# A change to a kernel

A Trainium2 kernel in raw Bass. Each change is traced through the code before it is run; then its result is given, and at the end why.

## The inputs

From the reference program:

~~~python
kernel_name = 'mk_seq_postln_d1_jaxref_r4_642d9f'
_drawn_inputs = setup_inputs
def setup_inputs(seed: int=0):
    np.random.seed(seed)
    _w = jnp.asarray
    def _L0_attn_setup():
        import jax, jax.numpy as jnp
        import numpy as np
        B, T, C, H = (4, 1024, 512, 16)
        Dh = C // H
        def _feature_map(x):
            return jax.nn.elu(x) + 1.0
        key = jax.random.key(seed)
        ks = jax.random.split(key, 7)
        s = 0.02
        return {'x': jax.random.normal(ks[0], (B, T, C), dtype=jnp.float32), 'cos': jax.random.uniform(ks[1], (T, Dh), dtype=jnp.float32), 'sin': jax.random.uniform(ks[2], (T, Dh), dtype=jnp.float32), 'Wq': jax.random.normal(ks[3], (C, C), dtype=jnp.float32) * s, 'Wk': jax.random.normal(ks[4], (C, C), dtype=jnp.float32) * s, 'Wv': jax.random.normal(ks[5], (C, C), dtype=jnp.float32) * s, 'Wo': jax.random.normal(ks[6], (C, C), dtype=jnp.float32) * s}
    _L0_attn_in = _L0_attn_setup()
    def _L0_ffn_setup():
        import jax, jax.numpy as jnp
        import numpy as np
        B, S, D, E, TOPK = (4, 512, 512, 8, 2)
        key = jax.random.key(seed)
        k1, k2, k3 = jax.random.split(key, 3)
        x = jax.random.normal(k1, (B, S, D), dtype=jnp.float32)
        gate_w = jax.random.normal(k2, (E, D), dtype=jnp.float32) * 0.02
        expert_w = jax.random.normal(k3, (E, D, D), dtype=jnp.float32) / np.sqrt(D)
        expert_b = jnp.zeros((E, D), dtype=jnp.float32)
        return {'x': x, 'gate_w': gate_w, 'expert_w': expert_w, 'expert_b': expert_b}
    _L0_ffn_in = _L0_ffn_setup()
    _d = {'L0_attn_x': _L0_attn_in['x'], 'L0_attn_cos': _L0_attn_in['cos'], 'L0_attn_sin': _L0_attn_in['sin'], 'L0_attn_Wq': _L0_attn_in['Wq'], 'L0_attn_Wk': _L0_attn_in['Wk'], 'L0_attn_Wv': _L0_attn_in['Wv'], 'L0_attn_Wo': _L0_attn_in['Wo'], 'L0_ffn_gate_w': _L0_ffn_in['gate_w'], 'L0_ffn_expert_w': _L0_ffn_in['expert_w'], 'L0_ffn_expert_b': _L0_ffn_in['expert_b']}
    _x0 = _d['L0_attn_x']
    _d['L0_attn_x'] = jax.random.normal(jax.random.fold_in(jax.random.key(seed), 1), (4, 512, 512), dtype=_x0.dtype)
    del _x0
    return _d
def setup_inputs(seed=0):
    import zlib
    import numpy as np
    out = dict(_drawn_inputs(seed))
    spreads = {'L0_ffn_expert_b': (0.0, 0.1)}
    factors = {'L0_attn_Wq': 6.525, 'L0_attn_Wk': 3.951}
    for name, (base, spread) in spreads.items():
        noise = np.random.default_rng([zlib.crc32(name.encode()), seed]).standard_normal(out[name].shape)
        drawn = base * np.exp(spread * noise) if base else spread * noise
        out[name] = jnp.asarray(drawn.astype(out[name].dtype))
    for name, factor in factors.items():
        out[name] = (out[name] * factor).astype(out[name].dtype)
    return out
~~~

## The kernel

This version passes the check below. Parts that the changes do not touch are left out, as marked.

~~~python
from contextlib import ExitStack
import concourse.bass as bass
from concourse import mybir
F32 = mybir.dt.float32
F32R = mybir.dt.float32r
I32 = mybir.dt.int32
ALU = mybir.AluOpType
ACT = mybir.ActivationFunctionType
AX_X = mybir.AxisListType.X
ds = bass.ds
P = 128
N_EXPERTS, N_TOKENS, TOP = 8, 2048, 2
# ... lines 13 to 18 stand in the diff
for _n, _w in _widths:
    COL[_n] = slice(C_END, C_END + _w)
    C_END += _w
NB, TPB = 4, 4
NT = NB * TPB
# ... lines 24 to 27 left out
CHUNKS = [_mixed] * (NB - 1) + [_last]
# ... lines 29 to 41 stand in the diff
            [("wo", c, 1), ("out", c, 2), ("xt", c, 0), ("en", d, 0)],
            [("nx", c, 1), ("tr", c, 2), ("lg", c, 0), ("en", d, 1)],
            [("wo", c, 2), ("out", c, 3), ("xt", c, 1), ("en", d, 2)],
# ... lines 45 to 51 stand in the diff
            kvs = {("K", 0): (c, 3), ("K", 1): (b, 0), ("K", 2): (b, 1), ("K", 3): (b, 2), ("Q", 0): (b, 3)}
# ... lines 53 to 57 left out
            if b == 2 and chunk[0] == "Q":
                e, k = chunk[1] // 2, chunk[1] % 2 * 2
                todo += [(n, e, k + i) for i in range(2) for n in ("eh", "el")]
# ... lines 61 to 76 stand in the diff
    HG = P // DH
    E = N_EXPERTS
    GW = P + 2
# ... lines 80 to 90 stand in the diff
        def sem(name):
            return ctx.enter_context(nc.semaphore(name))
        acc = sb("acc", [P, NT, C])
        rowT_hi = sb("rowT_hi", [P, 2, KC, P], F32R)
        rowT_lo = sb("rowT_lo", [P, 2, KC, P], F32R)
# ... lines 96 to 121 stand in the diff
        first = sb("first", [P, E])
        skip = sb("skip", [P, E])
        with ExitStack() as early:
# ... lines 125 to 138 left out
            kvbd = sb("kvbd", [P, KC, OW], F32, early)
# ... lines 140 to 153 stand in the diff
        bias_lo = sb("bias_lo", [P, C])
# ... lines 155 to 168 stand in the diff
        rank = cst[:, COL["RANK"]].rearrange("p (t e) -> p t e", e=E)
        ebase = cst[:, COL["EBASE"]].rearrange("p (t e) -> p t e", e=E)
        ps = ctx.enter_context(nc.psum_tensor("ps", [P, 8, C], F32))
        B_WO, B_KV, B_OUT, B_X1 = 2, 3, 5, 7
# ... lines 173 to 178 stand in the diff
            return 0 if m >= NT - TPB and m % 2 else B_OUT
# ... lines 180 to 182 left out
        cst_in, gate_in, x_in, bias_in = sem("cst_in"), sem("gate_in"), sem("x_in"), sem("bias_in")
# ... lines 184 to 197 stand in the diff
        ew_ready = sem("ew_ready")
        gate_hi_ready, gate_ready = sem("gate_hi_ready"), sem("gate_ready")
        proj_done, exp_done, kq_taken, kq_ready = sem("proj_done"), sem("exp_done"), sem("kq_taken"), sem("kq_ready")
        v_ready, kv_done, kvbd_ready = sem("v_ready"), sem("kv_done"), sem("kvbd_ready")
        out_done, den_ready, z_ready, attn_ready = sem("out_done"), sem("den_ready"), sem("z_ready"), sem("attn_ready")
        tr_done, attnT_hi_ready, attnT_ready = sem("tr_done"), sem("attnT_hi_ready"), sem("attnT_ready")
        wo_done, h_ready = sem("wo_done"), sem("h_ready")
        stats_ready, mv_ready, var_ready = sem("stats_ready"), sem("mv_ready"), sem("var_ready")
        rstd_ready, norm_ready, x1_ready = sem("rstd_ready"), sem("norm_ready"), sem("x1_ready")
# ... lines 207 to 218 stand in the diff
        def projected(b, kind, i):
            return NCH * b + CHUNKS[b].index((kind, i)) + 1
        def at_least(eng, semaphore, value):
            if value > 0:
                eng.wait_ge(semaphore, value)
# ... lines 224 to 230 left out
        def _(sp):
# ... lines 232 to 244 left out
                load_xT(0, i)
# ... lines 246 to 253 stand in the diff
                if name == "x":
                    load_xT(b, i)
                if name == "nx":
                    m = TPB * b + i
                    sp.wait_ge(x1_ready, m + 1)
# ... lines 259 to 269 left out
            sp.wait_ge(scattered, 16 * TOP * NT)
            def load_slots(s, q):
                if not isinstance(s, int) or s >= 2:
                    sp.wait_ge(slot_in_done[q], (s - q) * 8)
                row = sp.value_load(plan[0:1, 1, s:s + 1] if isinstance(s, int) else plan[0:1, 1, ds(s, 1)],
# ... lines 275 to 322 stand in the diff
                if name == "en":
                    enter(TPB * b + i)
# ... lines 325 to 359 stand in the diff
                tok = slice(i * P, (i + 1) * P)
# ... lines 361 to 372 left out
            def exp_of(b, kind, i):
# ... lines 374 to 376 left out
                nc.scalar.activation(exp_sb[:, n % 2, :], ps[:, at % 2, :], ACT.Exp).then_inc(exp_done, 1)
            def take_v(b, i):
                at = CHUNKS[b].index(("V", i))
                act.wait_ge(proj_done, projected(b, "V", i))
                act.wait_ge(zeroed, 2)
# ... lines 382 to 387 stand in the diff
                nc.scalar.copy(attnT_hi[:, :, :], ps[:, out_bank(m), :].rearrange("p (k t) -> p k t", k=KC))\
# ... lines 389 to 397 left out
            for name, b, i in TODO:
# ... lines 399 to 408 left out
                    expert_high(b, i)
# ... lines 410 to 418 stand in the diff
                    nc.scalar.copy(rowT_hi[:, m % 2, :, :], ps[:, B_X1, :].rearrange("p (k t) -> p k t", k=KC))\
                        .then_inc(x1T_hi_ready, 1)
                elif name == "gt" and i == 1:
                    act.wait_ge(diff_ready, b + 1)
                    nc.scalar.activation(g2[:, :], diff[:, :], ACT.Exp).then_inc(expd_ready, 1)
# ... lines 424 to 429 left out
            nc.scalar.copy(gT[:, :, :], ps[:, 5, :].rearrange("p (q t) -> p q t", q=NT // 4)).then_inc(gT_ready, 1)
            def row_high(s, q):
                act.wait_ge(rowtr_done, s + 1)
                if not isinstance(s, int) or s >= 2:
# ... lines 434 to 452 stand in the diff
            def link(ins):
                steps[0] += 1
                ins.then_inc(step, 1)
                dve.wait_ge(step, steps[0])
# ... lines 457 to 488 left out
            def take_out(m):
# ... lines 490 to 497 left out
                for c in range(2):
                    half = slice(c * 2 * P, (c + 1) * 2 * P)
                    nc.vector.tensor_tensor(
# ... lines 501 to 503 left out
                        .to_broadcast([P, 2, HG, DH]), ALU.mult).then_inc(attn_ready, 1)
            def attnT_low(m):
                dve.wait_ge(attnT_hi_ready, m + 1)
# ... lines 507 to 577 stand in the diff
            split_w(0, w_hl[:, 0], w_raw[0])
# ... lines 579 to 585 left out
            for name, b, i in TODO:
# ... lines 587 to 609 left out
                elif name == "lg":
                    dve.wait_ge(logits_done, m + 1)
                    nc.vector.tensor_reduce(logit[:, i, :], ps[:, B_X1, 0:2 * E].rearrange("p (a e) -> p e a", a=2),
                                            AX_X, ALU.add).then_inc(logits_read, 1)
                elif name == "gt":
# ... lines 615 to 621 stand in the diff
            link(nc.vector.tensor_tensor(before[:, :, :], tiles[:, :].unsqueeze(1).to_broadcast([P, E, E]),
# ... lines 623 to 642 left out
            for q in (2, 3):
                nc.vector.tensor_tensor(gate4[:, :, q * E:(q + 1) * E], gates[:, :, :],
                                        gate4[:, :, 0:E].bitcast(F32), ALU.subtract).then_inc(gate4_ready, 1)
# ... lines 646 to 648 left out
            def row_low(s, q):
# ... lines 650 to 663 stand in the diff
            link(nc.vector.tensor_scalar(bias_rows[:, :], bias_lo[:, :], is_lo, None, ALU.mult))
# ... lines 665 to 667 left out
            dve.wait_ge(x1_stored, 16 * NT)
            for t in range(NT):
                dve.wait_ge(bias_done, t + 1)
# ... lines 671 to 705 stand in the diff
                for k in range(KC):
# ... lines 707 to 710 left out
                    last = nc.tensor.matmul(bank, lhs_lo(k), rhs_hi(k), start=False, stop=(k == KC - 1))
# ... lines 712 to 769 left out
                      3 * KC if m == 0 else None).then_inc(wo_done, 1)
            def turn_x1(m):
                pe.wait_ge(x1_ready, m + 1)
                at_least(pe, logits_read, m)
                at_least(pe, place_read, m // TPB)
                for k in range(KC):
                    last = nc.tensor.transpose(ps[:, B_X1, k * P:(k + 1) * P], acc[:, m, k * P:(k + 1) * P], ident)
                last.then_inc(x1tr_done, 1)
            def logits(m):
                pe.wait_ge(x1T_ready, m + 1)
                to = ps[:, B_X1, 0:2 * E]
                for k in range(KC):
                    nc.tensor.matmul(to, rowT_hi[:, m % 2, k, :], gate_hl[:, k, :], start=(k == 0), stop=False)
# ... lines 783 to 794 stand in the diff
# ... lines 795 to 816 left out
            for q in range(NT // 4):
                last = nc.tensor.transpose(ps[:, 5, q * P:(q + 1) * P],
                                           gate4[:, 4 * q:4 * q + 4, :].rearrange("p t r -> p (t r)").bitcast(F32),
# ... lines 820 to 830 stand in the diff
                                  min_val=0, max_val=E - 1)
                pe.wait_ge(ew_ready, e * KC + KC)
                pe.wait_ge(rowT_ready, s + 1)
                if not isinstance(s, int) or s >= 2:
                    pe.wait_ge(y_used, s - 1)
                three(ps[:, q, :], lambda k: rowT_hi[:, q, k, :], lambda k: rowT_lo[:, q, k, :],
                      lambda k: ew[:, ds(e, 1), HIP, k, :], lambda k: ew[:, ds(e, 1), LOP, k, :]).then_inc(y_done, 1)
            pe.wait_ge(bias_ready, 1)
            pe.wait_ge(gT_ready, 1)
            for t in range(NT):
                at_least(pe, bias_used, t - 3)
                here = slice(t % 4 * 32, t % 4 * 32 + 32)
# ... lines 843 to 864 stand in the diff
# ... lines 865 to 867 left out
    B, T, C = x.shape
    rows = np.ascontiguousarray(x.reshape(B * T, C))
# ... lines 870 to 872 left out
    E = N_EXPERTS
    part, f32 = np.arange(P), np.float32
    consts = np.zeros((P, C_END), f32)
# ... lines 876 to 878 left out
    consts[:, COL["RANK"]] = np.tile(np.arange(E, 0, -1), 4)
    consts[:, COL["EBASE"]] = np.tile(np.arange(E) * REGION, 4)
# ... lines 881 to 883 left out
# ... lines 884 to 889 stand in the diff
        "wkT": by_block(L0_attn_Wk), "wvT": by_block(L0_attn_Wv),
        "wqT": by_block(L0_attn_Wq), "woT": by_block(L0_attn_Wo),
# ... lines 892 to 901 stand in the diff
    r = run_bass_kernel_spmd(nc, [arrays], core_ids=[0])
    return r.results[0]["out"].reshape(B, T, C)
~~~

## The check

Each version is built for the chip and then run in the instruction-level simulator with its race detector on. The run must end, and the outputs must be finite and agree with the reference within bounds. A version can fail by a data race, a semaphore race, a deadlock, NaN or inf, wrong values, a read of memory that it has not written, or a refusal by the build. The simulator fills memory that was never written with NaN and refuses most reads of bytes that still belong to an earlier tile.

## Change 1, to the kernel above

~~~diff
--- before.py
+++ after.py
@@ -13,6 +13,7 @@
 NS = TOP * N_TOKENS // P + N_EXPERTS - 1
 REGION = N_TOKENS
 TABLE = N_EXPERTS * REGION + N_EXPERTS * P
+ENTRY = 3
 _widths = [("IDENT", P), ("TRI", P), ("ONES", P), ("RANK", 4 * N_EXPERTS), ("EBASE", 4 * N_EXPERTS),
            ("BEFORE", N_EXPERTS ** 2), ("SLOT", NS), ("SLOTROW", NS), ("HI", 1), ("LO", 1), ("HALF", 2)]
 COL, C_END = {}, 0
@@ -29,13 +30,14 @@
 NCH = len(_mixed)
 KQ = [[c for c in chunks if c[0] != "V"] for chunks in CHUNKS]
 NKQ = len(KQ[0])
+GROUPS = [(0, 4), (4, 8), (8, 12), (12, 15), (15, 16)]
 def schedule():
     todo = []
     for b in range(NB):
         c, n, d = b - 1, b + 1, b - 2
         after = [
-            [("out", c, 0), ("gt", d, 0)],
-            [("gt", d, 1)],
+            [("lg", d, 3), ("gt", d, 0)],
+            [("out", c, 0), ("gt", d, 1)],
             [("tr", c, 0), ("gt", d, 2)],
             [("wo", c, 0), ("out", c, 1), ("rt", d, 0)],
             [("nx", c, 0), ("tr", c, 1)],
@@ -45,7 +47,7 @@
             [("nx", c, 2), ("tr", c, 3), ("lg", c, 1), ("en", d, 3)],
             [("wo", c, 3), ("xt", c, 2), ("x", n, 0)],
             [("nx", c, 3), ("lg", c, 2), ("x", n, 1), ("x", n, 2)],
-            [("xt", c, 3), ("x", n, 3), ("lg", c, 3)],
+            [("xt", c, 3), ("x", n, 3)],
         ]
         for chunk, steps in zip(CHUNKS[b], after):
             todo.append((chunk[0], b, chunk[1]))
@@ -61,16 +63,21 @@
     c, d = NB - 1, NB - 2
     def we(e, k):
         return [("eh", e, k), ("el", e, k)]
-    todo += [("out", c, 0), ("out", c, 1), ("gt", d, 0), ("tr", c, 0), ("tr", c, 1), ("wo", c, 0), ("gt", d, 1),
-             ("nx", c, 0), ("wo", c, 1), ("out", c, 2), ("gt", d, 2), ("rt", d, 0), ("tr", c, 2), ("xt", c, 0),
-             ("nx", c, 1), ("en", d, 0)] + we(2, 0) + we(2, 1) + [
-             ("wo", c, 2), ("out", c, 3), ("tr", c, 3), ("lg", c, 0), ("xt", c, 1), ("nx", c, 2), ("en", d, 1)] + \
-        we(2, 2) + we(2, 3) + [
-             ("wo", c, 3), ("lg", c, 1)] + we(3, 0) + we(3, 1) + [("xt", c, 2), ("nx", c, 3), ("lg", c, 2)] + \
-        we(3, 2) + we(3, 3) + [("xt", c, 3), ("en", d, 2), ("en", d, 3), ("lg", c, 3)] + [
-             ("gt", c, 0), ("gt", c, 1), ("gt", c, 2), ("rt", c, 0)] + [("en", c, t) for t in range(TPB)]
+    todo.remove(("wo", d, 3))
+    todo.remove(("nx", d, 3))
+    todo.remove(("xt", d, 3))
+    todo += [("out", c, 0), ("out", c, 1), ("wo", d, 3), ("tr", c, 0), ("tr", c, 1), ("nx", d, 3), ("wo", c, 0),
+             ("xt", d, 3), ("nx", c, 0), ("out", c, 2), ("lg", d, 3), ("wo", c, 1), ("gt", d, 0), ("tr", c, 2),
+             ("xt", c, 0), ("nx", c, 1)] + we(2, 0) + we(2, 1) + [
+             ("out", c, 3), ("gt", d, 1), ("wo", c, 2), ("tr", c, 3), ("lg", c, 0), ("xt", c, 1), ("nx", c, 2),
+             ("gt", d, 2)] + we(2, 2) + we(2, 3) + [
+             ("wo", c, 3), ("lg", c, 1), ("rt", d, 0), ("xt", c, 2)] + we(3, 0) + [
+             ("en", d, 0), ("lg", c, 2), ("gt", c, 0), ("nx", c, 3), ("gt", c, 1), ("xt", c, 3)] + we(3, 1) + [
+             ("gt", c, 2), ("en", d, 1), ("lg", c, 3), ("en", d, 2), ("en", d, 3), ("rt", c, 0)] + [
+             ("en", c, t) for t in range(3)] + [("gt", c + 1, t) for t in range(3)] + [("rt", c + 1, 0), ("en", c, 3)]
+    todo += we(3, 2) + we(3, 3)
     return todo
-def build(nc, x, xT, wkT, wvT, wqT, woT, gateT, expert_w, expert_b, consts, token_ids, out):
+def build(nc, x, xT, wkT, wvT, wqT, woT, gateT, expert_w, expert_b, consts, no_entries, entries, out):
     C = x.shape[-1]
     KC = C // P
     NH, DH = 16, 32
@@ -80,11 +87,12 @@
     OW = P + HG
     EPS = 1e-5
     HIP, LOP = 0, 1
+    RING = 4
     TODO = schedule()
     assert x.shape[0] == N_TOKENS == NT * P and expert_w.shape[0] == E and KC == 4
     x1_rows = nc.dram_tensor("x1_rows", (N_TOKENS, C), F32, kind="Internal").ap()
-    y_rows = nc.dram_tensor("y_rows", (NS * P, C), F32, kind="Internal").ap()
-    table = nc.dram_tensor("table", (TABLE, 2), I32, kind="Internal").ap()
+    y_rows = nc.dram_tensor("y_rows", (TOP * N_TOKENS + TABLE, C), F32, kind="Internal").ap()
+    table = nc.dram_tensor("table", (TABLE, ENTRY), I32, kind="Internal").ap()
     with ExitStack() as ctx:
         def sb(name, shape, dt=F32, stack=ctx):
             return stack.enter_context(nc.sbuf_tensor(name, shape, dt))
@@ -96,26 +104,26 @@
         gate_raw = sb("gate_raw", [P, KC, E])
         gate_hl = sb("gate_hl", [P, KC, 2 * E], F32R)
         cst = sb("cst", [P, C_END])
-        ids = sb("ids", [P, NT], I32)
         stats = sb("stats", [P, 6])
-        mv = sb("mv", [P, 2])
-        var_eps = sb("var_eps", [P, 1])
-        rstd = sb("rstd", [P, 1])
-        nbias = sb("nbias", [P, 1])
+        mv = sb("mv", [P, 2, 2])
+        var_eps = sb("var_eps", [P, 2])
+        rstd = sb("rstd", [P, 2])
+        nbias = sb("nbias", [P, 2])
         logit = sb("logit", [P, TPB, E])
         work = sb("work", [P, NT, E])
+        at1 = sb("at1", [P, TPB, E])
+        at2 = sb("at2", [P, TPB, E])
         one1 = sb("one1", [P, NT, E])
         one2 = sb("one2", [P, NT, E])
         chosen = sb("chosen", [P, NT, E])
         earlier = sb("earlier", [P, NT + 1, E])
-        place = sb("place", [P, NT, E])
         top1 = sb("top1", [P, TPB])
         top2 = sb("top2", [P, TPB])
-        pick = sb("pick", [P, NT])
+        pick = sb("pick", [P, TOP, TPB])
         diff = sb("diff", [P, TPB])
         g1 = sb("g1", [P, TPB])
         g2 = sb("g2", [P, TPB])
-        entry = sb("entry", [P, NT, TOP, 2], I32)
+        entry = sb("entry", [P, NT, TOP, ENTRY], I32)
         entry_at = sb("entry_at", [P, TOP, NT], I32)
         tiles_i = sb("tiles_i", [P, E], I32)
         tiles = sb("tiles", [P, E])
@@ -140,14 +148,15 @@
             attn = sb("attn", [P, 2, C], F32, early)
             attnT_hi = sb("attnT_hi", [P, KC, P], F32R, early)
             attnT_lo = sb("attnT_lo", [P, KC, P], F32R, early)
-            zeros = sb("zeros", [P, TABLE * 2 // P], I32, early)
             den = sb("den", [P, NH], F32, early)
             zden = sb("zden", [P, NH], F32, early)
         with ExitStack() as raws:
+            y_in = sb("y_in", [P, NT, TOP, C], F32, raws)
+        with ExitStack() as raws:
             ew = sb("ew", [P, E, 2, KC, C], F32R, raws)
         ew_raw = [sb(f"ew_raw{e}", [P, 2, KC, C]) for e in range(E)]
-        rows = sb("rows", [P, 2, C])
-        y_sb = sb("y_sb", [P, 2, C])
+        rows = sb("rows", [P, RING, C])
+        y_sb = sb("y_sb", [P, RING, C])
         bias_rows = sb("bias_rows", [P, C], F32R)
         bias_raw = sb("bias_raw", [P, C])
         bias_hi = sb("bias_hi", [P, C], F32R)
@@ -155,14 +164,12 @@
         gT = sb("gT", [P, NT // 4, P], F32R)
         gates = sb("gates", [P, NT, E])
         gate4 = sb("gate4", [P, NT, 4 * E], F32R)
-        y_at = sb("y_at", [P, TOP, NT], I32)
-        first_p = sb("first_p", [P, E])
         before = sb("before", [P, E, E])
         is_past = sb("is_past", [1, NS, E - 1])
         past_w = sb("past_w", [1, NS, E - 1])
         plan_f = sb("plan_f", [1, 2, NS])
         plan = sb("plan", [1, 2, NS], I32)
-        slot_in = sb("slot_in", [P, NS, 2], I32)
+        slot_in = sb("slot_in", [P, NS, ENTRY], I32)
         ident, minus_half = cst[:, COL["IDENT"]], cst[:, COL["HALF"]][:, 0:1]
         is_hi, is_lo = cst[:, COL["HI"]], cst[:, COL["LO"]]
         ones, tri = cst[:, COL["ONES"]], cst[:, COL["TRI"]]
@@ -173,6 +180,8 @@
         kv_ps = ps[:, B_KV:B_KV + 2, 0:2 * GW].rearrange("p b (g n) -> p b g n", g=2)
         kvbd_v = kvbd[:, :, :].rearrange("p (b g) n -> p b g n", g=2)
         PLACE, COUNT = slice(64, 64 + TPB * E), slice(128, 128 + E)
+        def place_bank(g):
+            return B_KV if GROUPS[g][0] >= NT - TPB else B_X1
         def bias_bank(t):
             return 2 + t % 4
         def out_bank(m):
@@ -184,14 +193,13 @@
         w_in = [sem(f"w{n}_in") for n in "kvqo"]
         xT_in = [sem(f"xT{i}_in") for i in range(TPB)]
         ew_in = [sem(f"ew{e}_in") for e in range(E)]
-        x1_stored, table_zeroed, scattered = sem("x1_stored"), sem("table_zeroed"), sem("scattered")
+        x1_stored, table_emptied, scattered = sem("x1_stored"), sem("table_emptied"), sem("scattered")
         slot_in_done = [sem("slot_in0"), sem("slot_in1")]
-        rows_in = [sem("rows_in0"), sem("rows_in1")]
-        y_stored = [sem("y_stored0"), sem("y_stored1")]
-        added = [[sem(f"added{c}_{q}") for q in range(4)] for c in range(TOP)]
-        stored = [sem("stored0"), sem("stored1")]
+        rows_in = [sem(f"rows_in{q}") for q in range(RING)]
+        y_stored = [sem(f"y_stored{q}") for q in range(RING)]
+        y_in_done = [sem(f"y_in{t}") for t in range(NT)]
+        stored = sem("stored")
         zeroed = sem("zeroed")
-        zeros_ready = sem("zeros_ready")
         xT_hi_ready, xT_ready = sem("xT_hi_ready"), sem("xT_ready")
         w_hi_ready, w_ready = sem("w_hi_ready"), sem("w_ready")
         ew_hi_ready = sem("ew_hi_ready")
@@ -207,12 +215,12 @@
         x1tr_done, x1T_hi_ready, x1T_ready = sem("x1tr_done"), sem("x1T_hi_ready"), sem("x1T_ready")
         logits_done, logits_read, step, diff_ready = sem("logits_done"), sem("logits_read"), sem("step"), sem("diff_ready")
         expd_ready, chosen_ready, place_done = sem("expd_ready"), sem("chosen_ready"), sem("place_done")
-        place_read, entry_ready, plan_ready, y_at_ready = sem("place_read"), sem("entry_ready"), sem("plan_ready"), sem("y_at_ready")
+        place_read, entry_ready, plan_ready = sem("place_read"), sem("entry_ready"), sem("plan_ready")
         gate4_ready, gtr_done, gT_ready = sem("gate4_ready"), sem("gtr_done"), sem("gT_ready")
         rowtr_done, rowT_hi_ready, rowT_ready = sem("rowtr_done"), sem("rowT_hi_ready"), sem("rowT_ready")
         y_done, y_used = sem("y_done"), sem("y_used")
         bias_hi_ready, bias_ready, bias_done, bias_used = sem("bias_hi_ready"), sem("bias_ready"), sem("bias_done"), sem("bias_used")
-        y_out = sem("y_out")
+        y_summed, y_added, y_out = sem("y_summed"), sem("y_added"), sem("y_out")
         ew_src = expert_w.rearrange("e (k p) o -> e p k o", p=P)
         def kq_number(b, kind, i):
             return KQ[b].index((kind, i)) + 1
@@ -246,8 +254,7 @@
             load_w(2, wqT, w_raw[2][:, LOP])
             load_w(3, woT, wo_raw[:, LOP])
             sp.dma_start(acc[:, :, :], x.rearrange("(t p) c -> p t c", p=P)).then_inc(x_in, 16)
-            sp.wait_ge(zeros_ready, 1)
-            sp.dma_start(table.rearrange("(p r) n -> p (r n)", p=P), zeros[:, :]).then_inc(table_zeroed, 16)
+            sp.dma_start(table, no_entries).then_inc(table_emptied, 16)
             load_expert(0)
             load_expert(1)
             for name, b, i in TODO:
@@ -275,48 +282,42 @@
                                     min_val=0, max_val=TABLE - P)
                 sp.dma_start(slot_in[:, s, :] if isinstance(s, int) else slot_in[:, ds(s, 1), :],
                              table[ds(row, P), :]).then_inc(slot_in_done[q], 16)
-            def store_y(s, q):
-                sp.wait_ge(y_used, s + 1)
-                sp.dma_start(y_rows[s * P:(s + 1) * P, :] if isinstance(s, int) else y_rows[ds(s * P, P), :],
-                             y_sb[:, q, :]).then_inc(y_stored[q], 16)
-            AHEAD = 6
-            for s in range(AHEAD):
-                load_slots(s, s % 2)
             for s in range(2):
-                store_y(s, s)
-                load_slots(s + AHEAD, s)
-            with sp.Fori(1, (NS - AHEAD - 1) // 2) as j:
+                load_slots(s, s)
+            with sp.Fori(1, NS // 2) as j:
                 for q in range(2):
-                    store_y(2 * j + q, q)
-                    load_slots(2 * j + (q + AHEAD), q)
-            for s in range(NS - AHEAD - 1, NS):
-                store_y(s, s % 2)
-                if s + AHEAD < NS:
-                    load_slots(s + AHEAD, s % 2)
+                    load_slots(2 * j + q, q)
+            load_slots(NS - 1, 0)
+            sp.wait_ge(ew_ready, E * KC)
+            sp.wait_ge(y_used, NS)
+            for q in range(RING):
+                sp.wait_ge(y_stored[q], 16 * ((NS - q + RING - 1) // RING))
+            for t in range(NT):
+                sp.dma_start(y_in[:, t, :, :], y_rows[TOP * t * P:TOP * (t + 1) * P, :]
+                             .rearrange("(p c) n -> p c n", c=TOP)).then_inc(y_in_done[t], 16)
             for t in range(NT):
                 sp.wait_ge(y_out, t + 1)
-                sp.dma_start(out[t * P:(t + 1) * P, :], y_sb[:, t % 2, :]).then_inc(stored[t % 2], 16)
-            for s in stored:
-                sp.wait_ge(s, 16 * (NT // 2))
+                sp.dma_start(out[t * P:(t + 1) * P, :], acc[:, t, :]).then_inc(stored, 16)
+            sp.wait_ge(stored, 16 * NT)
         @block.gpsimd
         def _(pool):
             pool.dma_start(cst[:, :], consts).then_inc(cst_in, 16)
             pool.dma_start(gate_raw[:, :, :], gateT).then_inc(gate_in, 16)
-            pool.dma_start(ids[:, :], token_ids).then_inc(gate_in, 16)
+            pool.dma_start(entry[:, :, :, :], entries).then_inc(gate_in, 16)
             nc.gpsimd.memset(kvbd[:, :, :], 0.0).then_inc(zeroed, 1)
             nc.gpsimd.memset(v_sb[:, :, :, :], 1.0).then_inc(zeroed, 1)
-            nc.gpsimd.memset(zeros[:, :], 0).then_inc(zeros_ready, 1)
             def power(n):
                 pool.wait_ge(var_ready, n + 1)
-                nc.gpsimd.tensor_tensor(rstd[:, :], var_eps[:, :], minus_half, ALU.pow).then_inc(rstd_ready, 1)
+                nc.gpsimd.tensor_tensor(rstd[:, n % 2:n % 2 + 1], var_eps[:, n % 2:n % 2 + 1], minus_half, ALU.pow).then_inc(rstd_ready, 1)
             def enter(t):
-                pool.wait_ge(entry_ready, t // TPB + 1)
+                group = [lo <= t < hi for lo, hi in GROUPS].index(True)
+                pool.wait_ge(entry_ready, group + 1)
                 for c in range(TOP):
                     pool.indirect_dma_start(
                         out=table, out_offset=bass.IndirectOffsetOnAxis(ap=entry_at[:, c, t:t + 1], axis=0),
                         in_=entry[:, t, c, :], in_offset=None).then_inc(scattered, 16)
             pool.wait_ge(cst_in, 16)
-            pool.wait_ge(table_zeroed, 16)
+            pool.wait_ge(table_emptied, 16)
             for name, b, i in TODO:
                 if name == "wo":
                     power(TPB * b + i)
@@ -325,35 +326,31 @@
                 if name == "el":
                     expert_low(pool, nc.gpsimd, b, i)
             pool.wait_ge(x1_stored, 16 * NT)
-            for s in range(NS):
-                if s == 4:
+            LATER = 4
+            for s in range(NS + LATER):
+                if s == LATER:
                     for k in range(KC):
                         expert_low(pool, nc.gpsimd, E - 1, k)
-                pool.wait_ge(slot_in_done[s % 2], 16 * (s // 2 + 1))
-                at_least(pool, rowtr_done, s - 1)
-                pool.indirect_dma_start(
-                    out=rows[:, s % 2, :], out_offset=None, in_=x1_rows,
-                    in_offset=bass.IndirectOffsetOnAxis(ap=slot_in[:, s, 0:1], axis=0)).then_inc(rows_in[s % 2], 16)
-            pool.wait_ge(y_at_ready, 1)
-            pool.wait_ge(bias_used, NT)
-            for s in range(2):
-                pool.wait_ge(y_stored[s], 16 * ((NS + 1 - s) // 2))
-            def add(c, t):
-                if c == 1:
-                    pool.wait_ge(added[0][t % 4], 16 * (t // 4 + 1))
-                pool.indirect_dma_start(
-                    out=acc[:, t, :], out_offset=None, in_=y_rows,
-                    in_offset=bass.IndirectOffsetOnAxis(ap=y_at[:, c, t:t + 1], axis=0),
-                    compute_op=ALU.add).then_inc(added[c][t % 4], 16)
+                if s < NS:
+                    pool.wait_ge(slot_in_done[s % 2], 16 * (s // 2 + 1))
+                    at_least(pool, rowtr_done, s - RING + 1)
+                    pool.indirect_dma_start(
+                        out=rows[:, s % RING, :], out_offset=None, in_=x1_rows,
+                        in_offset=bass.IndirectOffsetOnAxis(ap=slot_in[:, s, 0:1], axis=0))\
+                        .then_inc(rows_in[s % RING], 16)
+                if s >= LATER:
+                    z = s - LATER
+                    pool.wait_ge(y_used, z + 1)
+                    pool.indirect_dma_start(
+                        out=y_rows, out_offset=bass.IndirectOffsetOnAxis(ap=slot_in[:, z, 2:3], axis=0),
+                        in_=y_sb[:, z % RING, :], in_offset=None).then_inc(y_stored[z % RING], 16)
             for t in range(NT + 2):
                 if t < NT:
-                    add(0, t)
+                    pool.wait_ge(y_in_done[t], 16)
+                    nc.gpsimd.tensor_tensor(y_in[:, t, 0, :], y_in[:, t, 0, :], y_in[:, t, 1, :], ALU.add)\
+                        .then_inc(y_summed, 1)
                 if t >= 2:
-                    add(1, t - 2)
-                if t >= 5:
-                    power(NT + t - 5)
-            for t in range(NT - 3, NT):
-                power(NT + t)
+                    power(NT + t - 2)
         @block.scalar
         def _(act):
             def split_x(b, i):
@@ -382,6 +379,10 @@
                 at_least(act, kv_done, TPB * b + i - 1)
                 nc.scalar.copy(v_sb[:, i % 2, :, 0:P],
                                ps[:, at % 2, :].rearrange("p (g n) -> p g n", g=KC)).then_inc(v_ready, 1)
+            def normalise(n, m, ready):
+                act.wait_ge(norm_ready, n + 1)
+                nc.scalar.activation(acc[:, m, :], acc[:, m, :], ACT.Identity, bias=nbias[:, n % 2:n % 2 + 1],
+                                     scale=rstd[:, n % 2:n % 2 + 1]).then_inc(ready, 1)
             def attnT_high(m):
                 act.wait_ge(tr_done, m + 1)
                 at_least(act, wo_done, m)
@@ -410,9 +411,7 @@
                 elif name == "tr":
                     attnT_high(m)
                 elif name == "nx":
-                    act.wait_ge(norm_ready, m + 1)
-                    nc.scalar.activation(acc[:, m, :], acc[:, m, :], ACT.Identity, bias=nbias[:, :],
-                                         scale=rstd[:, :]).then_inc(x1_ready, 1)
+                    normalise(m, m, x1_ready)
                 elif name == "xt":
                     act.wait_ge(x1tr_done, m + 1)
                     at_least(act, logits_done, m - 1)
@@ -434,19 +433,15 @@
                     act.wait_ge(y_done, s - 1)
                 nc.scalar.copy(rowT_hi[:, q, :, :], ps[:, 6 + q, :].rearrange("p (k t) -> p k t", k=KC))\
                     .then_inc(rowT_hi_ready, 1)
-            for s in range(4):
+            for s in range(RING):
                 row_high(s, s % 2)
-            with act.Fori(2, NS // 2) as j:
-                row_high(2 * j, 0)
-                row_high(2 * j + 1, 1)
-            row_high(NS - 1, 0)
+            with act.Fori(1, NS // RING) as j:
+                for q in range(RING):
+                    row_high(RING * j + q, q % 2)
+            for s in range(NS // RING * RING, NS):
+                row_high(s, s % 2)
             for t in range(NT):
-                act.wait_ge(norm_ready, NT + t + 1)
-                if t < 2:
-                    act.wait_ge(y_stored[t], 16 * ((NS + 1 - t) // 2))
-                at_least(act, stored[t % 2], 16 * (t // 2))
-                nc.scalar.activation(y_sb[:, t % 2, :], acc[:, t, :], ACT.Identity, bias=nbias[:, :],
-                                     scale=rstd[:, :]).then_inc(y_out, 1)
+                normalise(NT + t, t, y_out)
         @block.vector
         def _(dve):
             steps = [0]
@@ -507,71 +502,70 @@
                 nc.vector.tensor_tensor(attnT_lo[:, :, :], ps[:, out_bank(m), :].rearrange("p (k t) -> p k t", k=KC),
                                         attnT_hi[:, :, :].bitcast(F32), ALU.subtract).then_inc(attnT_ready, 1)
             def statistics(n, a):
+                q = n % 2
                 nc.vector.bn_stats(stats[:, :], a).then_inc(stats_ready, 1)
                 dve.wait_ge(stats_ready, n + 1)
-                nc.vector.bn_aggr(mv[:, :], stats[:, :]).then_inc(mv_ready, 1)
+                nc.vector.bn_aggr(mv[:, q, :], stats[:, :]).then_inc(mv_ready, 1)
                 dve.wait_ge(mv_ready, n + 1)
-                nc.vector.tensor_scalar(var_eps[:, :], mv[:, 1:2], EPS, None, ALU.add).then_inc(var_ready, 1)
+                nc.vector.tensor_scalar(var_eps[:, q:q + 1], mv[:, q, 1:2], EPS, None, ALU.add).then_inc(var_ready, 1)
             def norm_bias(n):
+                q = n % 2
                 dve.wait_ge(rstd_ready, n + 1)
-                nc.vector.tensor_scalar(nbias[:, :], mv[:, 0:1], rstd[:, 0:1], -1.0, ALU.mult, ALU.mult)\
+                nc.vector.tensor_scalar(nbias[:, q:q + 1], mv[:, q, 0:1], rstd[:, q:q + 1], -1.0, ALU.mult, ALU.mult)\
                     .then_inc(norm_ready, 1)
             def take_wo(m):
                 dve.wait_ge(wo_done, m + 1)
                 a = acc[:, m, :]
                 nc.vector.tensor_tensor(a, ps[:, B_WO, :], a, ALU.add).then_inc(h_ready, 1)
                 dve.wait_ge(h_ready, m + 1)
-                at_least(dve, x1_ready, m)
+                at_least(dve, x1_ready, m - 1)
                 statistics(m, a)
-            def argmax(one, top):
-                w, p = work[:, 0:TPB, :], pick[:, 0:TPB]
-                link(nc.vector.tensor_reduce(top[:, :], w, AX_X, ALU.max))
-                link(nc.vector.tensor_tensor(one, w, top[:, :].unsqueeze(2).to_broadcast([P, TPB, E]), ALU.is_equal))
-                link(nc.vector.tensor_tensor(one, one, rank, ALU.mult))
+            def argmax(w, one, top, p, ranks):
+                like = [P, one.shape[1], E]
+                link(nc.vector.tensor_reduce(top, w, AX_X, ALU.max))
+                link(nc.vector.tensor_tensor(one, w, top.unsqueeze(2).to_broadcast(like), ALU.is_equal))
+                link(nc.vector.tensor_tensor(one, one, ranks, ALU.mult))
                 link(nc.vector.tensor_reduce(p, one, AX_X, ALU.max))
-                link(nc.vector.tensor_tensor(one, one, p.unsqueeze(2).to_broadcast([P, TPB, E]), ALU.is_equal))
-            def choose(b, part):
-                at = slice(TPB * b, TPB * b + TPB)
-                w, o1, o2 = work[:, 0:TPB, :], one1[:, at, :], one2[:, at, :]
+                link(nc.vector.tensor_tensor(one, one, p.unsqueeze(2).to_broadcast(like), ALU.is_equal))
+            def choose(g, part):
+                lo, hi = GROUPS[g]
+                n, at, l = hi - lo, slice(lo, hi), slice(lo % TPB, lo % TPB + hi - lo)
+                w, o1, o2, p, ranks = work[:, 0:n, :], one1[:, at, :], one2[:, at, :], pick[:, 0, 0:n], rank[:, 0:n, :]
+                t1, t2 = top1[:, 0:n], top2[:, 0:n]
                 if part == 0:
-                    dve.wait_ge(logits_read, TPB * b + TPB)
-                    link(nc.vector.tensor_copy(w, logit[:, :, :]))
-                    argmax(o1, top1)
+                    dve.wait_ge(logits_read, hi)
+                    argmax(logit[:, l, :], o1, t1, p, ranks)
                 elif part == 1:
                     link(nc.vector.tensor_scalar(w, o1, -3.0e38, None, ALU.mult))
-                    link(nc.vector.tensor_tensor(w, w, logit[:, :, :], ALU.add))
-                    argmax(o2, top2)
-                    nc.vector.tensor_tensor(diff[:, :], top2[:, :], top1[:, :], ALU.subtract).then_inc(diff_ready, 1)
+                    link(nc.vector.tensor_tensor(w, w, logit[:, l, :], ALU.add))
+                    argmax(w, o2, t2, p, ranks)
+                    nc.vector.tensor_tensor(diff[:, 0:n], t2, t1, ALU.subtract).then_inc(diff_ready, 1)
                 else:
                     nc.vector.tensor_tensor(chosen[:, at, :], o1, o2, ALU.add).then_inc(chosen_ready, 1)
-                    dve.wait_ge(chosen_ready, (TPB + 1) * b + 1)
-                    for t in range(TPB * b, TPB * b + TPB):
+                    dve.wait_ge(chosen_ready, lo + g + 1)
+                    for t in range(lo, hi):
                         nc.vector.tensor_tensor(earlier[:, t + 1, :], earlier[:, t, :], chosen[:, t, :], ALU.add)\
                             .then_inc(chosen_ready, 1)
-                        dve.wait_ge(chosen_ready, (TPB + 1) * b + 2 + t - TPB * b)
-                    dve.wait_ge(expd_ready, b + 1)
-                    link(nc.vector.tensor_scalar(g1[:, :], g2[:, :], 1.0, None, ALU.add))
-                    link(nc.vector.reciprocal(g1[:, :], g1[:, :]))
-                    link(nc.vector.tensor_tensor(g2[:, :], g2[:, :], g1[:, :], ALU.mult))
-                    for c, g in enumerate((g1, g2)):
-                        nc.vector.tensor_copy(entry[:, at, c, 1].bitcast(F32), g[:, :])
-                        last = nc.vector.tensor_copy(entry[:, at, c, 0], ids[:, at])
-                    link(last)
-            def enter(b):
-                at = slice(TPB * b, TPB * b + TPB)
-                w = work[:, 0:TPB, :]
-                dve.wait_ge(place_done, b + 1)
-                nc.vector.tensor_copy(place[:, at, :], ps[:, B_X1, PLACE].rearrange("p (t e) -> p t e", e=E))\
+                        dve.wait_ge(chosen_ready, t + g + 2)
+                    dve.wait_ge(expd_ready, g + 1)
+                    a, z = g1[:, 0:n], g2[:, 0:n]
+                    link(nc.vector.tensor_scalar(a, z, 1.0, None, ALU.add))
+                    link(nc.vector.reciprocal(a, a))
+                    nc.vector.tensor_copy(entry[:, at, 0, 1].bitcast(F32), a)
+                    link(nc.vector.tensor_tensor(entry[:, at, 1, 1].bitcast(F32), z, a, ALU.mult))
+            def enter(g):
+                lo, hi = GROUPS[g]
+                n, at = hi - lo, slice(lo, hi)
+                dve.wait_ge(place_done, g + 1)
+                nc.vector.tensor_tensor(work[:, 0:n, :], ps[:, place_bank(g), PLACE][:, 0:n * E]
+                                        .rearrange("p (t e) -> p t e", e=E), ebase[:, 0:n, :], ALU.add)\
                     .then_inc(place_read, 1)
-                dve.wait_ge(place_read, b + 1)
-                for c, one in enumerate((one1, one2)):
-                    link(nc.vector.tensor_tensor(w, place[:, at, :], ebase, ALU.add))
-                    link(nc.vector.tensor_tensor(w, w, one[:, at, :], ALU.mult))
-                    link(nc.vector.tensor_reduce(pick[:, 0:TPB], w, AX_X, ALU.add))
-                    last = nc.vector.tensor_copy(entry_at[:, c, at], pick[:, 0:TPB])
-                    if c == 0:
-                        link(last)
-                last.then_inc(entry_ready, 1)
+                dve.wait_ge(place_read, g + 1)
+                nc.vector.tensor_tensor(at1[:, 0:n, :], work[:, 0:n, :], one1[:, at, :], ALU.mult)
+                link(nc.vector.tensor_tensor(at2[:, 0:n, :], work[:, 0:n, :], one2[:, at, :], ALU.mult))
+                nc.vector.tensor_reduce(pick[:, 0, 0:n], at1[:, 0:n, :], AX_X, ALU.add)
+                link(nc.vector.tensor_reduce(pick[:, 1, 0:n], at2[:, 0:n, :], AX_X, ALU.add))
+                nc.vector.tensor_copy(entry_at[:, :, at], pick[:, :, 0:n]).then_inc(entry_ready, 1)
             dve.wait_ge(cst_in, 16)
             link(nc.vector.memset(earlier[:, 0, :], 0.0))
             split_x(0, 0)
@@ -615,7 +609,7 @@
                     choose(b, i)
                 elif name == "rt":
                     enter(b)
-            link(nc.vector.tensor_scalar(tiles_i[:, :], ps[:, B_X1, COUNT], float(P - 1), None, ALU.add))
+            link(nc.vector.tensor_scalar(tiles_i[:, :], ps[:, B_KV, COUNT], float(P - 1), None, ALU.add))
             link(nc.vector.tensor_scalar(tiles_i[:, :], tiles_i[:, :], P.bit_length() - 1, None,
                                          ALU.logical_shift_right))
             link(nc.vector.tensor_copy(tiles[:, :], tiles_i[:, :]))
@@ -650,14 +644,12 @@
                 dve.wait_ge(rowT_hi_ready, s + 1)
                 nc.vector.tensor_tensor(rowT_lo[:, q, :, :], ps[:, 6 + q, :].rearrange("p (k t) -> p k t", k=KC),
                                         rowT_hi[:, q, :, :].bitcast(F32), ALU.subtract).then_inc(rowT_ready, 1)
-            def take_y(s, q):
+            def take_y(s, q, nth):
                 dve.wait_ge(y_done, s + 1)
-                if not isinstance(s, int):
-                    dve.wait_ge(y_stored[q], 16 * ((s - q) // 2) if isinstance(s, int) else s * 8 - 8 * q)
-                elif s >= 2:
-                    dve.wait_ge(y_stored[q], 16 * (s // 2))
+                if not isinstance(s, int) or s >= RING:
+                    dve.wait_ge(y_stored[q], 16 * nth)
                 gate = slot_in[:, s, 1:2] if isinstance(s, int) else slot_in[:, ds(s, 1), 1]
-                nc.vector.tensor_scalar(y_sb[:, q, :], ps[:, q, :], gate.bitcast(F32), None, ALU.mult)\
+                nc.vector.tensor_scalar(y_sb[:, q, :], ps[:, q % 2, :], gate.bitcast(F32), None, ALU.mult)\
                     .then_inc(y_used, 1)
             dve.wait_ge(bias_hi_ready, 1)
             link(nc.vector.tensor_tensor(bias_lo[:, :], bias_raw[:, :], bias_hi[:, :].bitcast(F32), ALU.subtract))
@@ -671,35 +663,27 @@
                 nc.vector.tensor_tensor(acc[:, t, :], ps[:, bias_bank(t), :], acc[:, t, :], ALU.add)\
                     .then_inc(bias_used, 1)
             row_low(0, 0)
-            row_low(1, 1)
-            take_y(0, 0)
-            row_low(2, 0)
-            take_y(1, 1)
-            row_low(3, 1)
-            take_y(2, 0)
-            link(nc.vector.tensor_scalar(first_p[:, :], first[:, :], float(P), None, ALU.mult))
-            for c, one in enumerate((one1, one2)):
-                link(nc.vector.tensor_tensor(work[:, :, :], place[:, :, :],
-                                             first_p[:, :].unsqueeze(1).to_broadcast([P, NT, E]), ALU.add))
-                link(nc.vector.tensor_tensor(work[:, :, :], work[:, :, :], one[:, :, :], ALU.mult))
-                link(nc.vector.tensor_reduce(pick[:, :], work[:, :, :], AX_X, ALU.add))
-                last = nc.vector.tensor_copy(y_at[:, c, :], pick[:, :])
-                if c == 0:
-                    link(last)
-            last.then_inc(y_at_ready, 1)
-            with dve.Fori(2, NS // 2) as j:
-                row_low(2 * j, 0)
-                take_y(2 * j - 1, 1)
-                row_low(2 * j + 1, 1)
-                take_y(2 * j, 0)
-            row_low(NS - 1, 0)
-            take_y(NS - 2, 1)
-            take_y(NS - 1, 0)
-            for t in range(NT):
-                dve.wait_ge(added[1][t % 4], 16 * (t // 4 + 1))
-                dve.wait_ge(y_out, t) if t else dve.wait_ge(x1_ready, NT)
-                statistics(NT + t, acc[:, t, :])
-                norm_bias(NT + t)
+            for s in range(RING):
+                row_low(s + 1, (s + 1) % 2)
+                take_y(s, s, 0)
+            with dve.Fori(1, NS // RING) as j:
+                for q in range(RING):
+                    row_low(RING * j + (q + 1), (q + 1) % 2)
+                    take_y(RING * j + q, q, j)
+            for s in range(NS // RING * RING, NS):
+                if s + 1 < NS:
+                    row_low(s + 1, (s + 1) % 2)
+                take_y(s, s % RING, s // RING)
+            for t in range(NT + 1):
+                if t < NT:
+                    dve.wait_ge(y_summed, t + 1)
+                    nc.vector.tensor_tensor(acc[:, t, :], acc[:, t, :], y_in[:, t, 0, :], ALU.add).then_inc(y_added, 1)
+                    dve.wait_ge(y_added, t + 1)
+                    dve.wait_ge(x1_ready, NT)
+                    at_least(dve, y_out, t - 1)
+                    statistics(NT + t, acc[:, t, :])
+                if t:
+                    norm_bias(NT + t - 1)
         @block.tensor
         def _(pe):
             def three(bank, lhs_hi, lhs_lo, rhs_hi, rhs_lo, arrived=None):
@@ -783,12 +767,16 @@
                     last = nc.tensor.matmul(to, rowT_lo[:, m % 2, k, :], gate_hl[:, k, :], start=False,
                                             stop=(k == KC - 1))
                 last.then_inc(logits_done, 1)
-            def places(b):
-                at = slice(TPB * b, TPB * b + TPB)
-                pe.wait_ge(chosen_ready, (TPB + 1) * (b + 1))
-                to = ps[:, B_X1, PLACE]
-                if b == NB - 1:
-                    nc.tensor.matmul(ps[:, B_X1, COUNT], ones, earlier[:, NT, :], start=True, stop=True)
+            def places(g):
+                lo, hi = GROUPS[g]
+                at, bank = slice(lo, hi), place_bank(g)
+                pe.wait_ge(chosen_ready, hi + g + 1)
+                if bank != B_X1:
+                    pe.wait_ge(kvbd_ready, 2 * HG * NB)
+                if g == len(GROUPS) - 1:
+                    pe.wait_ge(place_read, g)
+                    nc.tensor.matmul(ps[:, bank, COUNT], ones, earlier[:, NT, :], start=True, stop=True)
+                to = ps[:, bank, PLACE][:, 0:(hi - lo) * E]
                 nc.tensor.matmul(to, tri, chosen[:, at, :].rearrange("p t e -> p (t e)"), start=True, stop=False)
                 nc.tensor.matmul(to, ones, earlier[:, at, :].rearrange("p t e -> p (t e)"), start=False, stop=True)\
                     .then_inc(place_done, 1)
@@ -820,11 +808,12 @@
                                            ident)
             last.then_inc(gtr_done, 1)
             def turn_rows(s, q, nth):
-                pe.wait_ge(rows_in[q], nth)
+                pe.wait_ge(rows_in[q], 16 * nth)
                 if not isinstance(s, int) or s >= 2:
                     pe.wait_ge(rowT_ready, s - 1)
                 for k in range(KC):
-                    last = nc.tensor.transpose(ps[:, 6 + q, k * P:(k + 1) * P], rows[:, q, k * P:(k + 1) * P], ident)
+                    last = nc.tensor.transpose(ps[:, 6 + q % 2, k * P:(k + 1) * P], rows[:, q, k * P:(k + 1) * P],
+                                               ident)
                 last.then_inc(rowtr_done, 1)
             def expert(s, q):
                 e = pe.value_load(plan[0:1, 0, s:s + 1] if isinstance(s, int) else plan[0:1, 0, ds(s, 1)],
@@ -843,22 +832,19 @@
                 nc.tensor.matmul(ps[:, bias_bank(t), :], gT[here, t // 4, :], bias_rows[here, :],
                                  start=True, stop=True).then_inc(bias_done, 1)
             pe.wait_ge(plan_ready, 1)
-            turn_rows(0, 0, 16)
-            turn_rows(1, 1, 16)
-            expert(0, 0)
-            turn_rows(2, 0, 32)
-            expert(1, 1)
-            turn_rows(3, 1, 32)
-            expert(2, 0)
-            with pe.Fori(2, NS // 2) as j:
-                turn_rows(2 * j, 0, 16 * j + 16)
-                expert(2 * j - 1, 1)
-                turn_rows(2 * j + 1, 1, 16 * j + 16)
-                expert(2 * j, 0)
-            turn_rows(NS - 1, 0, 16 * (NS // 2) + 16)
-            expert(NS - 2, 1)
-            expert(NS - 1, 0)
-_INS = ["x", "xT", "wkT", "wvT", "wqT", "woT", "gateT", "expert_w", "expert_b", "consts", "token_ids"]
+            turn_rows(0, 0, 1)
+            for s in range(RING):
+                turn_rows(s + 1, (s + 1) % RING, (s + 1) // RING + 1)
+                expert(s, s % 2)
+            with pe.Fori(1, NS // RING) as j:
+                for q in range(RING):
+                    turn_rows(RING * j + (q + 1), (q + 1) % RING, j + ((q + 1) // RING + 1))
+                    expert(RING * j + q, q % 2)
+            for s in range(NS // RING * RING, NS):
+                if s + 1 < NS:
+                    turn_rows(s + 1, (s + 1) % RING, (s + 1) // RING + 1)
+                expert(s, s % 2)
+_INS = ["x", "xT", "wkT", "wvT", "wqT", "woT", "gateT", "expert_w", "expert_b", "consts", "no_entries", "entries"]
 def kernel(L0_attn_x, L0_attn_cos, L0_attn_sin, L0_attn_Wq, L0_attn_Wk, L0_attn_Wv, L0_attn_Wo,
            L0_ffn_gate_w, L0_ffn_expert_w, L0_ffn_expert_b):
     import numpy as np
@@ -884,6 +870,11 @@
     consts[:, COL["HI"]] = part[:, None] // E % 2 == 0
     consts[:, COL["LO"]] = part[:, None] // E % 2 == 1
     consts[:, COL["HALF"]] = -0.5
+    no_entries = np.zeros((TABLE, ENTRY), np.int32)
+    no_entries[:, 2] = TOP * N_TOKENS + np.arange(TABLE)
+    entries = np.zeros((P, NT, TOP, ENTRY), np.int32)
+    entries[..., 0] = (np.arange(NT)[None, :] * P + part[:, None])[:, :, None]
+    entries[..., 2] = entries[..., 0] * TOP + np.arange(TOP)
     arrays = {
         "x": rows,
         "xT": np.ascontiguousarray(rows.reshape(-1, P, C // P, P).transpose(0, 3, 2, 1)).reshape(-1, P, C),
@@ -892,10 +883,11 @@
         "gateT": by_block(L0_ffn_gate_w),
         "expert_w": np.asarray(L0_ffn_expert_w), "expert_b": np.asarray(L0_ffn_expert_b),
         "consts": consts,
-        "token_ids": np.ascontiguousarray(np.arange(B * T, dtype=np.int32).reshape(-1, P).T),
+        "no_entries": no_entries,
+        "entries": entries,
     }
     nc = bacc.Bacc("TRN2", target_bir_lowering=False, num_devices=1)
-    args = [nc.dram_tensor(n, arrays[n].shape, I32 if n == "token_ids" else F32, kind="ExternalInput").ap()
+    args = [nc.dram_tensor(n, arrays[n].shape, I32 if n in ("no_entries", "entries") else F32, kind="ExternalInput").ap()
             for n in _INS]
     out = nc.dram_tensor("out", rows.shape, F32, kind="ExternalOutput").ap()
     build(nc, *args, out)
~~~

### Trace

1. Hunks in order.
- ENTRY=3 and GROUPS of 4, 4, 4, 3, 1 tokens tiles; `schedule()` moves "lg" (c,3) to the next block and rewrites the tail.
- Arguments `no_entries`, `entries`; RING=4; larger `y_rows` and three-column `table`.
- SBUF: paired `mv`, `var_eps`, `rstd`, `nbias`; new `at1`, `at2`, `y_in`; `place`, `ids`, `zeros`, `first_p`, `y_at` dropped; `rows`, `y_sb` grow to four.
- `place_bank`: B_KV for groups 3 and 4. Semaphores: four `rows_in` and `y_stored`, sixteen `y_in_done`, one `stored`.
- SP: table filled from DRAM, slot loads, sixteen `y_in` loads, output from `acc`.
- Pool: gathers, scatters to `y_rows` four slots later, sums, powers. ScalarE: `normalise`, ring loops.
- VectorE: grouped `choose` and `enter`, ring loops, new tail. TensorE: grouped `places`, ring loops.
- Host arrays `no_entries`, `entries`.

2. Slot loads: NS = 32 + 7 = 39. `load_slots` runs 0, 1, then j = 1..18 gives 2..37, then 38. Slot 2 waits 8·2 = 16; slot 38 waits 304 = 16·19, and even slots 0..36 number 19. Each semaphore has one DMA in flight, as the Trainium skill's DMA page advises, so each count waited for here means that a particular transfer has landed. This closes.

3. Rows ring: slot s waits `rowtr_done` s-3, so slot s-4 has been transposed. TensorE waits `16 * nth`. At s = 3 the turn is slot 4, nth 2; at j = 8, q = 3 it is slot 36, nth 8 + 2 = 10; slots 0, 4, .., 36 number 10. The tail turns 37 and 38 with nth 10. The counts agree.

4. `y_sb` ring: slot 4 waits `y_stored[0]` at 16, slot 35 waits `y_stored[3]` at 128, slot 36 waits `y_stored[0]` at 144. Pool scatters z = s-4 after `y_used` z+1. Can the gather of s block the scatter of s-4? Beside its slot load it needs only transpose s-4, and its rows were already gathered. No cycle there. SP's final counts are 10, 10, 10, 9 slots, total 39.

5. `y_in` takes 64 KiB per partition and shares addresses with `ew`. SP waits `ew_ready` E*KC and `y_used` NS; the latter follows `y_done` NS, hence every matmul that reads `ew`. Each `y_in` load also follows all four `y_stored`. The overlay closes.

6. Are scatter rows unique? Real entries carry 2·token + c, below 4096; padding carries 4096 + its table index. `y_rows` has 4096 + 17408 rows, enough for both. Distinct table rows give distinct targets.

7. Group bookkeeping: `chosen_ready` after group g is hi + g + 1: 5, 10, 15, 19, 21. `places(g)` waits the same numbers. In group 4, `logit` slice 3:4 and group 3's 0:3 match tiles 12..15. The full-width Exp reads stale but written columns of `diff`, and VectorE reads back only n of them. These agree.

8. Now the order of `TODO` against waits that were not changed. `turn_x1(m)` still reads `at_least(pe, logits_read, m)` and `at_least(pe, place_read, m // TPB)`. The first trip with a positive place count is m = 4: it needs `place_read` 1, from `enter(0)`. In block b = 2, c = 1 and d = 0, the list has ("rt", d, 0) in its fourth row, before the row with ("xt", c, 0). That holds. For m = 8 in block 3, `enter(1)` likewise comes first.

9. For m = 12, tile ("xt", c, 0) with c = 3, the wait is `place_read` ≥ 12 // 4 = 3. The increments are one per `enter(g)`: the third is `enter(2)`, called by VectorE at ("rt", 2, 0). The old tail had ("rt", d, 0) directly before ("tr", c, 2), ("xt", c, 0). The new tail reads, in order: ("gt", d, 0), ("tr", c, 2), ("xt", c, 0), ("nx", c, 1), .., ("gt", d, 1), .., ("lg", c, 0), .., ("gt", d, 2), .., ("wo", c, 3), ("lg", c, 1), ("rt", d, 0). So xt(12) now stands well before rt(2).

10. Could VectorE run ahead to rt(2) while TensorE waits? VectorE walks the same `TODO`. Before rt(2) it meets ("lg", 3, 0), whose printed body is `dve.wait_ge(logits_done, m + 1)`, that is 13. The thirteenth `logits_done` is from `logits(12)`, which begins `pe.wait_ge(x1T_ready, m + 1)` = 13. The high half of that transpose is copied by ScalarE after `act.wait_ge(x1tr_done, m + 1)` = 13, and `x1tr_done` 13 comes only from `turn_x1(12)`. That instruction is behind `place_read` ≥ 3.

11. Does the placing of TensorE's call to `places` matter, since that dispatch is left out? Even if it came earlier, `places(2)` waits `chosen_ready` 12 + 2 + 1 = 15. The last of those is produced by `choose(2, 2)` at ("gt", 2, 2), which VectorE reaches only after ("lg", 3, 0). And `place_read` itself rises only in `enter`. The circle is independent of the unseen lines: turn_x1(12) → place_read 3 → VectorE past lg(12) → logits_done 13 → x1T_ready 13 → x1tr_done 13 → turn_x1(12).

12. Is another source of `place_read` present? The only `.then_inc(place_read, 1)` is in `enter`, one per group; two have occurred (groups 0 and 1) when TensorE arrives. The value stays 2.

13. Remaining places: groups 3 and 4 in B_KV wait for `kvbd_ready`, and COUNT waits `place_read` 4 before it clears the bank's bits; both look sound. In the last phase, `statistics(n)` reuses half n % 2 after `y_out` n-1, so the scale and bias in use are kept. These places are beyond the block in any case.

14. Forecast: the finding of steps 9 to 12 is certain on every schedule and is met in the last attention block, before the expert phase. TensorE, VectorE and ScalarE should stop on one another, with Pool and SP stopping behind them. No race or value fault seen earlier competes with it.

Verdict before the run: it deadlocks (chance of passing: 3 in 100).

### Result

The version deadlocked.

~~~text
DeadlockException: Deadlock detected!
simulate(): machine quiescent with 17 timeline(s) still parked — deadlock:
  Core 0: ACT waits for PE, PE waits for DVE, DVE waits for ACT.
  The program has branches, so an instruction said to be still to come may never run.
  Core 0: ACT is stuck at I-1297 (EventSemaphore, just before kernel.py:418): x1tr_done (Sem181) is 12 and must be >= 13. PE I-4159 (Matmult, kernel.py:760) would add 1, but comes 3 instructions after I-4156, where PE is stuck; 3 more instructions would add to it.
  Core 0: PE is stuck at I-4156 (Matmult, kernel.py
~~~

## Trying a fix

Steps 9 to 12 found it. ACT's `x1tr_done` 12, needed 13, is the missing `turn_x1(12)`; PE's cut line I-4156 is likely its `place_read` wait for 3. The wait should count only ("rt") entries before that ("xt"): two for m = 12 and 13, three for 14 and 15.

~~~diff
--- before.py
+++ after.py
@@ -756,5 +756,6 @@
                 pe.wait_ge(x1_ready, m + 1)
                 at_least(pe, logits_read, m)
-                at_least(pe, place_read, m // TPB)
+                before_xt = TODO[:TODO.index(("xt", m // TPB, m % TPB))]
+                at_least(pe, place_read, [name for name, _, _ in before_xt].count("rt"))
                 for k in range(KC):
                     last = nc.tensor.transpose(ps[:, B_X1, k * P:(k + 1) * P], acc[:, m, k * P:(k + 1) * P], ident)
~~~

Tiles 12 and 13 now wait for two place reads. Tiles 4 to 11 keep their counts, and tiles 14 and 15 wait for three, so group 2 is read before B_X1 is turned over. Groups 3 and 4 use B_KV. The order is safe if TensorE calls `places` at "rt", which is unseen. The later phases, unreached so far, may hide a race on `ew` overlays or in the new rings. Chance of passing: 80 in 100.

The patched version failed with a data race.

~~~text
PsumBankConflict: PSUM bank conflict (core 0): DVE READ(ps) and the earlier PE WRITE(ps) both use PSUM bank 7, partitions 0-31, and nothing orders them: the earlier instruction is PE instruction #1134 and engine DVE is only synchronized with PE instructions through #1132. Two engines may not access one 2048-byte PSUM bank within the same 32-partition quadrant at the same time, reads included and whether or not their bytes overlap (here partitions 0-127 on PE and 0-127 on DVE): the bank is one single-ported RAM per partition and the hardware does not arbitrate. On trn2 the NEFF runs to completion and NRT reports TRAINIUM_NC_ERROR_TYPE_PSUM_COLLISION (NRT_EXEC_COMPLETED_WITH_ERR, code 1004), a colliding read can return corrupted data and a colliding Activation or DVE write is mostly dropped; measured for every pairing of a PE write, an Activation read or write and a DVE read or write in one block, clean across quadrants and across banks. Order the two with a semaphore wait, or put them on different banks. (neuron-cc's scheduler fences such pairs, in a pass concourse does not run; Tile 
~~~

### A second try, on top of the first

The deadlock is gone and a bank conflict that it hid now shows. The message names a DVE read of bank 7, B_X1, ordered after PE #1132, against a PE write, #1134. Change 1 puts ("lg", c, 1) directly before ("rt", d, 0), where TensorE likely calls `places(2)`. VectorE reads the logits of tile 13 after `logits_done` 14, while `places(2)` waits only for `chosen_ready` 15, raised at ("gt", d, 2), before that read. So its matmul may write the bank during the read. It must wait until the logits issued before it are read: `logits_read` 4, 8 and 14 for groups 0, 1 and 2. Moving "rt" ahead of the "lg" would set the logits' matmul against `enter(2)`. Groups 3 and 4 use B_KV; `turn_x1` already waits for `logits_read`.

~~~diff
--- before.py
+++ after.py
@@ -775,4 +775,7 @@
                 if bank != B_X1:
                     pe.wait_ge(kvbd_ready, 2 * HG * NB)
+                else:
+                    before_rt = TODO[:TODO.index(("rt", g, 0))]
+                    pe.wait_ge(logits_read, [name for name, _, _ in before_rt].count("lg"))
                 if g == len(GROUPS) - 1:
                     pe.wait_ge(place_read, g)
~~~

The wait puts `places(2)` after the read of tile 13's logits; the next transpose, tile 14, waits for place read 3. Groups 0 and 1 wait for counts already reached. If TensorE called `places` at "gt" instead, a wait for 14 would deadlock, but that placing would not give this conflict. The B_KV groups, the `ew` overlays, the `y_in` region and the new rings have likely not run yet and may hold another fault. Chance of passing: 77 in 100.

The patched version passed the check.

The pass confirms that both waits suffice in the simulator; the patched version was not run on a chip. It also bears out the guess at left-out lines: a wait for 14 could not be met if TensorE called `places(2)` ahead of `logits(13)`. The first forecast's "The order is safe if TensorE calls `places` at "rt"" is false: that placing gave the conflict. The patch cures both faults; it gives up only the overlap of `places(2)` with that read.

## Why change 1 failed

A wait placed ahead, through other engines, of its only increment is never met; that rule comes from the code. Before the change, the tail had ("rt", d, 0) ahead of ("xt", c, 0), so `m // TPB` both was reachable and kept the x1 transposes from overwriting unread places in `B_X1`. For tiles 12 and 13 there are now no places of group 2 to protect. A chip would hang too; the skill's hang page names unsatisfiable semaphore waits as a cause.

The second fault has another rule, from the skill's PSUM page: a TensorE write and a VectorE read may not meet in one bank and quadrant, whichever columns they use. `places` had no wait on `logits_read`, and before the change needed none. Every logits read issued before it also preceded, on VectorE, the `chosen_ready` count that it waits for. The new tail puts ("lg", c, 0) and ("lg", c, 1) between ("gt", d, 1) and ("rt", d, 0), the second of them after ("gt", d, 2), so that count no longer covers tile 13's read.

The trace in hindsight. Step 9 decided the deadlock, with steps 10 to 12 closing the circle. Step 13 has a false statement: "reuses half n % 2 after `y_out` n-1"; the code waits `at_least(dve, y_out, t - 1)` with n = NT + t, so the value is n - 17. The circle of step 11 runs through `logits_done`; it is a true dependency, but the message has VectorE waiting for ScalarE, so it likely stops earlier, at xt(12). The trace checked groups 3 and 4 in `B_KV` but not `places(2)` against the logits read next to it in `B_X1`. The pass of the patched version leaves no doubt in the simulator about the ring counts and the `y_in` overlay, which the patches do not touch.

To carry over. When a change reorders a work list that several engines walk in order, recompute each unchanged wait whose count depends on that order, and check that the increment it needs does not itself depend on work behind the wait. Then check, for each PSUM bank and quadrant that two engines use, that each access, reads included, is still ordered, directly or through other waits, against the other engine's reads and writes that now stand next to it.
